# A change to a kernel

A Trainium2 kernel in raw Bass. Each change is traced through the code before it is run; then its result is given, and at the end why.

## The inputs

From the reference program:

~~~python
kernel_name = 'mk_cond_seq_d1_seqx_r4_6f64ac'
~~~

The reference program's inputs, by name, type and shape:

~~~text
x: float32 [64, 64, 256]
itok_B_0_2: int32 [64]
L0_cond_w1_nr: float32 [256, 256]
L0_cond_b1_nr: float32 [256]
L0_cond_w2_nr: float32 [256, 256]
L0_cond_b2_nr: float32 [256]
L0_cond_w1_tsr: float32 [256, 256]
L0_cond_b1_tsr: float32 [256]
L0_cond_w2_tsr: float32 [256, 256]
L0_cond_b2_tsr: float32 [256]
L0_cond_w1_sr: float32 [256, 512]
L0_cond_b1_sr: float32 [512]
L0_cond_w2_sr: float32 [512, 256]
L0_cond_b2_sr: float32 [256]
L0_cond_w3_sr: float32 [256, 256]
L0_cond_b3_sr: float32 [256]
L0_cond_gamma: float32 [256]
L0_cond_beta: float32 [256]
~~~

## The kernel

This version passes the check below. Parts that the changes do not touch are left out, as marked.

~~~python
from contextlib import ExitStack
import concourse.bass as bass
from concourse import mybir
ALU = mybir.AluOpType
ACT = mybir.ActivationFunctionType
AX = mybir.AxisListType
F32 = mybir.dt.float32
F32R = mybir.dt.float32r
I32 = mybir.dt.int32
U32 = mybir.dt.uint32
P = 128
EPS = 1e-5
NONE, SR, TSR, NR, HALF_TSR, HALF_NR, EMPTY = range(7)
ROUTES = 4
def build_cond_mlp(nc, x, cond, w1_nr, b1_nr, w2_nr, b2_nr, w1_tsr, b1_tsr, w2_tsr, b2_tsr,
                   w1_sr, b1_sr, w2_sr, b2_sr, w3_sr, b3_sr, gamma, beta, out):
    B, T, H = x.shape
    KT = H // P
    HT = w1_sr.shape[1] // P
    PER = 512 // T
    TT = PER * T // P
    ROWS = P // PER
    SLOTS = B // PER + ROUTES - 2
    GROUPS = SLOTS + 1
    MIN_GROUPS = B // PER
    NROWS = B * ROWS
    PLACES = SLOTS * PER
    POOL_TT = TT - 1
    HPER, HTT, HROWS = PER // 2, TT // 2, 2 * ROWS
    HNROWS = B * HROWS
    FAR = 1024.0
    assert KT == 2 and HT == 4 and TT * ROWS == T and TT == 4 and B % PER == 0
    with ExitStack() as ctx:
        def sb(name, shape, dt=F32):
            return ctx.enter_context(nc.sbuf_tensor(name, shape, dt))
        def sem(name):
            return ctx.enter_context(nc.semaphore(name))
# ... lines 38 to 44 left out
        wf_hi = sb("wf_hi", [P, ROUTES * KT * H], F32R)
        wf_lo = sb("wf_lo", [P, ROUTES * KT * H], F32R)
        bias_rows = sb("bias_rows", [16, P])
        bias_cols = sb("bias_cols", [P, 16])
        bf_raw = sb("bf_raw", [2, ROUTES * H])
        bf_round = sb("bf_round", [2, ROUTES * H], F32R)
        bf_parts = sb("bf_parts", [P, ROUTES * H], F32R)
        bias_b = sb("bias_b", [P, ROUTES * H])
# ... lines 53 to 56 left out
        ident = sb("ident", [P, P])
# ... lines 58 to 65 left out
        before = sb("before", [B, ROUTES])
# ... lines 67 to 85 left out
        base = sb("base", [B, 1])
# ... lines 87 to 92 left out
        slot_id = sb("slot_id", [B, GROUPS])
# ... lines 94 to 105 left out
        ends = sb("ends", [1, ROUTES + 2])
        ended = sb("ended", [1, GROUPS, ROUTES + 2])
# ... lines 108 to 122 left out
        def psum(name, banks):
            return ctx.enter_context(nc.psum_tensor(name, [P, banks, 512], F32))
# ... lines 125 to 130 left out
        w_in = [sem(f"w_in{i}") for i in range(7)]
        rows_in = sem("rows_in")
        bf_in = sem("bf_in")
        bias_in = sem("bias_in")
        seeded = sem("seeded")
        bcast_in = sem("bcast_in")
        consts = sem("consts")
        pool_step = sem("pool_step")
        zeroed = sem("zeroed")
        dve_step = sem("dve_step")
        own_done = sem("own_done")
        counts_ps = sem("counts_ps")
        place_done = sem("place_done")
        rows_ps = sem("rows_ps")
        load_idx_done = sem("load_idx_done")
        store_idx_done = sem("store_idx_done")
        at_place_done = sem("at_place_done")
        places_ps = sem("places_ps")
        place_tab_done = sem("place_tab_done")
# ... lines 150 to 157 left out
        wf_lo_done = sem("wf_lo_done")
# ... lines 159 to 184 left out
        ORDER_CONSTS, CONSTS = 10, 17
        WARM = 10
        EARLY = 3
        HID = 6
        SHORT, SHORT_STEP = (4, 6), (4, 2)
        def w_part(raw, src, hi, lo):
            return raw, src.rearrange("(k p) n -> p k n", p=P), hi, lo
        def w1_part(lo, hi, src):
            return w_part(w1_raw[:, :, lo:hi], src, w1_hi[:, :, lo:hi], w1_lo[:, :, lo:hi])
        def wf_part(n, route, src):
            cols = slice(route * KT * H, (route + 1) * KT * H)
            return w_part(wf_raw[:, n], src, wf_hi[:, cols].rearrange("p (k n) -> p k n", k=KT),
                          wf_lo[:, cols].rearrange("p (k n) -> p k n", k=KT))
        W_L1 = [w1_part(0, 512, w1_sr), w_part(w2_raw[:, :, :], w2_sr, w2_hi[:, :, :], w2_lo[:, :, :]),
                w1_part(512, 768, w1_tsr), w1_part(768, 1024, w1_nr)]
        W_F = [wf_part(0, SR, w3_sr), wf_part(1, TSR, w2_tsr), wf_part(2, NR, w2_nr)]
        L1_COL = {SR: 0, TSR: 512, NR: 768}
        L1_WAIT = {SR: 1, TSR: 3, NR: 4}
        def upto_x(g):
            return g + 2
# ... lines 205 to 211 left out
        def spread(row, tiles):
            return row[:, :].rearrange("p (a h) -> p a h", a=1).broadcast_to([P, tiles, H])
        def load_classes(eng, name):
            regs = [eng.alloc_register(f"{name}{s}") for s in range(GROUPS)]
            eng.load(regs, cls_tab[0:1, 0:GROUPS])
            return [eng.snap(r, min_val=0, max_val=EMPTY) for r in regs]
        def load_places(eng, regs, row, first, hi):
            eng.load(regs, place_tab[0:1, row, first:first + len(regs)])
            return [eng.snap(r, min_val=0, max_val=hi) for r in regs]
        def store_part(eng, seq_regs, taken_regs, g, first):
            eng.wait_ge(place_tab_done, 1)
            taken = load_places(eng, taken_regs, 1, g * PER + first, 1)
            seqs = load_places(eng, seq_regs, 0, g * PER + first, B - 1)
            eng.wait_ge(o_pool, g + 1)
            eng.wait_ge(o_dve, 2 * (g + 1))
            for j in range(PER // 2):
                rows = slice((first + j) * ROWS, (first + j + 1) * ROWS)
                eng.dma_start(out[bass.ds(seqs[j], 1), :, :].rearrange("a (q t) h -> (a q) t h", t=TT),
                              xs[g][rows, :, :], cond=(taken[j] > 0)).then_inc(stored_last, 16)
        def store_half_part(eng, seq_regs, taken_regs, g, first):
            eng.wait_ge(place_tab_done, 1)
            taken = load_places(eng, taken_regs[0:HPER // 2], 1, PLACES + first, 1)
            seqs = load_places(eng, seq_regs[0:HPER // 2], 0, PLACES + first, B - 1)
            eng.wait_ge(o_dve, 2 * (g + 1))
            for j in range(HPER // 2):
                rows = slice((first + j) * HROWS, (first + j + 1) * HROWS)
                eng.dma_start(out[bass.ds(seqs[j], 1), :, :].rearrange("a (q t) h -> (a q) t h", t=HTT),
                              xs_half[rows, :, :], cond=(taken[j] > 0)).then_inc(stored_last, 16)
        def each_step(eng, cls, step, half, finish):
            def end(s):
                with eng.If(cls[s] < EMPTY):
                    half(s)
                with eng.Else():
                    finish(s - 1)
# ... lines 246 to 278 left out
                    half_part(n)
                with eng.Else():
                    pass
        @block.sync
        def _(sp):
            sp.dma_start(cond_col[:, :], cond.rearrange("(b a) -> b a", a=1)).then_inc(cond_in, 16)
            for i in (0, 1):
                sp.dma_start(W_L1[i][0], W_L1[i][1]).then_inc(w_in[i], 16)
            sp.dma_start(W_F[0][0], W_F[0][1]).then_inc(w_in[4], 16)
            sp.wait_ge(zeroed, 2)
            for r, b in ((SR, b3_sr), (TSR, b2_tsr), (NR, b2_nr)):
                sp.dma_start(bf_raw[:, r * H:(r + 1) * H], b.rearrange("(a n) -> a n", a=1).broadcast_to([2, H])
                             ).then_inc(bf_in, 16)
            for dst, b in ((gamma_b, gamma), (beta_b, beta)):
                sp.dma_start(dst[:, :], b.rearrange("(a n) -> a n", a=1).broadcast_to([P, H])
                             ).then_inc(bcast_in, 16)
            sp.wait_ge(x_loaded[0], 16)
            for i in (2, 3):
                sp.dma_start(W_L1[i][0], W_L1[i][1]).then_inc(w_in[i], 16)
            for i in (1, 2):
                sp.dma_start(W_F[i][0], W_F[i][1]).then_inc(w_in[4 + i], 16)
            for r, b in ((SR, b3_sr), (TSR, b2_tsr), (NR, b2_nr)):
                sp.dma_start(bias_b[:, r * H:(r + 1) * H], b.rearrange("(a n) -> a n", a=1).broadcast_to([P, H])
                             ).then_inc(bias_in, 16)
            sp.wait_ge(tab_done, 1)
            cls = load_classes(sp, "sp_cls")
            seq_regs = [sp.alloc_register(f"sp_seq{j}") for j in range(PER // 2)]
            taken_regs = [sp.alloc_register(f"sp_taken{j}") for j in range(PER // 2)]
            def sp_finish(g):
                store_part(sp, seq_regs, taken_regs, g - 1, 0)
                for s in range(g + 1):
                    if s != g - 1:
                        sp.wait_ge(stored[s], 16)
            def sp_half(g):
                store_half_part(sp, seq_regs, taken_regs, g, 0)
                sp.sem_inc(stored_last, 16 * (PER - HPER))
                for s in range(g):
                    sp.wait_ge(stored[s], 16)
            each_step(sp, cls, lambda s: None, sp_half, sp_finish)
            sp.wait_ge(stored_last, 16 * PER)
        @block.gpsimd
        def _(pool):
            nc.gpsimd.iota(route_id[:, :], [[-1, ROUTES]], base=NR, channel_multiplier=0,
                           allow_small_or_imprecise_dtypes=True).then_inc(consts, 1)
            nc.gpsimd.memset(ones_b[:, :], 1.0).then_inc(consts, 1)
            nc.gpsimd.memset(tri[:, :], 1.0).then_inc(pool_step, 1)
            nc.gpsimd.memset(bias_rows[:, :], 0.0).then_inc(zeroed, 1)
            pool.wait_ge(pool_step, 1)
            nc.gpsimd.affine_select(out=tri[:, :], in_=tri[:, :], compare_op=ALU.is_ge, fill=0.0,
                                    base=-1, pattern=[[1, B]], channel_multiplier=-1).then_inc(consts, 1)
            for first, n, base_at in ((0, TSR, 0), (TSR, 1, HPER), (NR, ROUTES - NR, 0)):
                nc.gpsimd.iota(steps_of[:, first:first + n, :], [[0, n], [PER, PER]], base=base_at,
                               channel_multiplier=0, allow_small_or_imprecise_dtypes=True).then_inc(consts, 1)
            nc.gpsimd.iota(full[:, :], [[PER, PER]], base=PER, channel_multiplier=0,
                           allow_small_or_imprecise_dtypes=True).then_inc(consts, 1)
            nc.gpsimd.iota(slot_id[:, :], [[1, GROUPS]], base=0, channel_multiplier=0,
                           allow_small_or_imprecise_dtypes=True).then_inc(consts, 1)
            nc.gpsimd.iota(row_place[:, :], [[1, PER], [0, ROWS]], base=0, channel_multiplier=0,
                           allow_small_or_imprecise_dtypes=True).then_inc(consts, 1)
            nc.gpsimd.iota(row_val[:, :], [[0, PER], [1, ROWS]], base=-NROWS, channel_multiplier=ROWS,
                           allow_small_or_imprecise_dtypes=True).then_inc(consts, 1)
            nc.gpsimd.iota(minus_row[:, :], [[0, 1]], base=0, channel_multiplier=-1,
                           allow_small_or_imprecise_dtypes=True).then_inc(consts, 1)
            nc.gpsimd.memset(ident[:, :], 0.0).then_inc(pool_step, 1)
            pool.wait_ge(pool_step, 2)
            nc.gpsimd.affine_select(out=ident[:, :], in_=ident[:, :], compare_op=ALU.not_equal, fill=1.0,
                                    base=0, pattern=[[-1, P]], channel_multiplier=1).then_inc(consts, 1)
            nc.gpsimd.memset(bf_raw[:, NONE * H:(NONE + 1) * H], 0.0).then_inc(zeroed, 1)
            nc.gpsimd.memset(bias_b[:, NONE * H:(NONE + 1) * H], 0.0).then_inc(zeroed, 1)
            nc.gpsimd.iota(place_id[:, :], [[1, PLACES]], base=0, channel_multiplier=0,
                           allow_small_or_imprecise_dtypes=True).then_inc(consts, 1)
            nc.gpsimd.iota(seq_ones[:, 0:1], [[0, 1]], base=0, channel_multiplier=1,
                           allow_small_or_imprecise_dtypes=True).then_inc(consts, 1)
            nc.gpsimd.memset(seq_ones[:, 1:2], 1.0).then_inc(consts, 1)
            nc.gpsimd.iota(half_row_place[:, :], [[1, HPER], [0, HROWS]], base=0, channel_multiplier=0,
                           allow_small_or_imprecise_dtypes=True).then_inc(consts, 1)
            nc.gpsimd.iota(half_row_val[:, :], [[0, HPER], [1, HROWS]], base=-HNROWS, channel_multiplier=HROWS,
                           allow_small_or_imprecise_dtypes=True).then_inc(consts, 1)
            nc.gpsimd.memset(half[:, :], -0.5).then_inc(pool_step, 1)
            x_rows = x.rearrange("b (q t) h -> (b q) (t h)", t=TT)
            out_rows = out.rearrange("b (q t) h -> (b q) (t h)", t=TT)
            half_x_rows = x.rearrange("b (q t) h -> (b q) (t h)", t=HTT)
            def gather(s):
                nc.gpsimd.indirect_dma_start(
                    out=xs[s][:, :, :].rearrange("p t h -> p (t h)"), out_offset=None, in_=x_rows,
                    in_offset=bass.IndirectOffsetOnAxis(ap=load_idx[:, s:s + 1], axis=0)
                ).then_inc(x_loaded[s], 16)
            none = slice(NONE * KT * H, (NONE + 1) * KT * H)
            for w in (wf_hi, wf_lo):
                nc.gpsimd.memset(w[:, none].bitcast(F32), 0.0).then_inc(wf_lo_done, 1)
            pool.wait_ge(load_idx_done, 1)
            for s in range(EARLY):
                gather(s)
            pool.wait_ge(w_lo_done, 2)
            for i, (raw, _, hi, lo) in enumerate(W_F):
                pool.wait_ge(wf_hi_done, i + 1)
                nc.gpsimd.tensor_tensor(lo.rearrange("p k n -> p (k n)"), raw.rearrange("p k n -> p (k n)"),
                                        hi.bitcast(F32).rearrange("p k n -> p (k n)"), ALU.subtract
                                        ).then_inc(wf_lo_done, 1)
            for s in range(EARLY, SLOTS):
                gather(s)
            pool.wait_ge(half_idx_done, 1)
            nc.gpsimd.indirect_dma_start(
                out=xs_half[:, :, :].rearrange("p t h -> p (t h)"), out_offset=None, in_=half_x_rows,
                in_offset=bass.IndirectOffsetOnAxis(ap=half_load_idx[:, 0:1], axis=0)).then_inc(half_loaded, 16)
            pool.wait_ge(bcast_in, 16 * 2)
            pool.wait_ge(pool_step, 3)
            pool.wait_ge(tab_done, 1)
            cls = load_classes(pool, "pool_cls")
            last_row = pool.alloc_register("last_row")
            pool.reg_mov(last_row, NROWS - 1)
            def root(g, n=TT):
                pool.wait_ge(mv_done, g + 1)
                nc.gpsimd.tensor_tensor(rstd[:, g, 0:n], var_eps[:, g, 0:n], half[:, 0:n], ALU.pow
                                        ).then_inc(rstd_step, 1)
            def shifted(g):
                pool.wait_ge(rstd_step, g + 1)
                nc.gpsimd.tensor_tensor(shift[:, g, :], rstd[:, g, :], neg_mean[:, g, :], ALU.mult
                                        ).then_inc(rstd_done, 1)
            def times_gamma(g, n, z_count):
                tiles = xs[g][:, 0:n, :]
                pool.wait_ge(z_done, TT * g + z_count)
                nc.gpsimd.tensor_tensor(tiles, tiles, spread(gamma_b, n), ALU.mult).then_inc(gam_pool, 1)
            def plus_beta(g, n):
                tiles = xs[g][:, 0:n, :]
                pool.wait_ge(gam_pool, g + 1)
                nc.gpsimd.tensor_tensor(tiles, tiles, spread(beta_b, n), ALU.add).then_inc(o_pool, 1)
            def scatter(g, last):
                if g == 0:
                    pool.wait_ge(store_idx_done, 1)
                if not last:
                    pool.wait_ge(o_pool, g + 1)
                pool.wait_ge(o_dve, 2 * (g + 1))
                nc.gpsimd.indirect_dma_start(
                    out=out_rows, out_offset=bass.IndirectOffsetOnAxis(ap=store_idx[:, g:g + 1], axis=0),
                    in_=xs[g][:, :, :].rearrange("p t h -> p (t h)"), in_offset=None,
                    bounds_check=last_row, oob_is_err=False).then_inc(stored[g], 16)
            def pool_group(g):
                if g > 0:
                    times_gamma(g - 1, POOL_TT, TT)
                root(g)
                shifted(g)
                if g > 0:
                    plus_beta(g - 1, POOL_TT)
                    scatter(g - 1, False)
            def pool_step_of(s):
                if s > 0:
                    pool_group(s - 1)
            def pool_finish(g):
                root(g)
                times_gamma(g - 1, 2, 2)
                plus_beta(g - 1, 2)
                scatter(g, True)
            def pool_half(g):
                times_gamma(g - 2, 2, TT)
                plus_beta(g - 2, 2)
                root(g - 1)
                scatter(g - 2, False)
                root(g, HTT)
                scatter(g - 1, True)
            each_step(pool, cls, pool_step_of, pool_half, pool_finish)
        @block.scalar
        def _(act):
            act.wait_ge(zeroed, 1)
            for row, b in ((4 * SR, b1_sr), (4 * TSR, b1_tsr), (4 * NR, b1_nr), (14, b2_sr)):
                n = b.shape[0] // P
                act.dma_start(bias_rows[row:row + n, :], b.rearrange("(m p) -> m p", p=P)).then_inc(rows_in, 16)
            act.wait_ge(consts, CONSTS)
            nc.scalar.activation(warm[:, :], ident[0:1, 0:1], ACT.Gelu)
            nc.scalar.activation(ident_r[:, :], ident[:, :], ACT.Copy).then_inc(ident_done, 1)
            def w_high(i):
                act.wait_ge(w_in[i], 16)
                nc.scalar.activation(W_L1[i][2], W_L1[i][0], ACT.Copy).then_inc(w_hi_done, 1)
            def wf_high(i):
                act.wait_ge(w_in[4 + i], 16)
                nc.scalar.activation(W_F[i][2], W_F[i][0], ACT.Copy).then_inc(wf_hi_done, 1)
            def other_routes():
                for i in (2, 3):
                    w_high(i)
                for i in (1, 2):
                    wf_high(i)
            def x_high(g):
                act.wait_ge(xT_ready, upto_x(g))
                nc.scalar.activation(x_hi[g % 2][:, :, :], ps_x[:, :, :], ACT.Copy).then_inc(x_hi_done, 1)
            def x_high_half(g):
                act.wait_ge(xT_ready, upto_x(g))
                nc.scalar.activation(x_hi[g % 2][:, :, 0:HTT * P], ps_x[:, :, 0:HTT * P], ACT.Copy
                                     ).then_inc(x_hi_done, 1)
            def seed(g):
                if g == 0:
                    act.wait_ge(zeroed, 3)
                    act.wait_ge(bias_in, 16 * 3)
                else:
                    act.wait_ge(y_done, g)
                b_at = act.snap(cls[g].with_bounds(max_val=NR) * H)
                nc.scalar.activation(
                    ps_f[:, :, :].rearrange("p b (t h) -> p (b t) h", t=2),
                    bias_b[:, bass.ds(b_at, H)].rearrange("p (a h) -> p a h", a=1).broadcast_to([P, TT, H]),
                    ACT.Copy).then_inc(seeded, 1)
            def gelu(bank, hi, bias, nth, count):
                act.wait_ge(mm_ready, nth)
                nc.scalar.activation(hi, bank, ACT.Gelu, bias=bias)
                nc.scalar.activation(bank, bank, ACT.Gelu, bias=bias).then_inc(gelu_done, count)
            def z(g, t, dst):
                nc.scalar.activation(dst, xs[g][:, t, :], ACT.Identity, bias=shift[:, g, t:t + 1],
                                     scale=rstd[:, g, t:t + 1]).then_inc(z_done, 1)
            def normed(g):
                act.wait_ge(rstd_done, g + 1)
                if g > 0:
                    act.wait_ge(o_dve, 2 * g)
                z(g, TT - 1, ps_z[:, 0, 0:H])
                for t in range(TT - 1):
                    z(g, t, xs[g][:, t, :])
            def normed_shared(g):
                act.wait_ge(rstd_done, g + 1)
                act.wait_ge(o_dve, 2 * g)
                for t in (2, 3):
                    z(g, t, ps_z[:, 0, (t - 2) * H:(t - 1) * H])
                for t in (0, 1):
                    z(g, t, xs[g][:, t, :])
            def normed_second(g):
                act.wait_ge(rstd_done, g + 1)
                for t in range(TT):
                    z(g, t, xs[g][:, t, :] if t < 2 else ps_a[0][:, 0, (t - 2) * H:(t - 1) * H])
            seq_regs = [act.alloc_register(f"act_seq{j}") for j in range(PER // 2)]
            taken_regs = [act.alloc_register(f"act_taken{j}") for j in range(PER // 2)]
            w_high(0)
            w_high(1)
            wf_high(0)
            act.wait_ge(bf_in, 16 * 3)
            nc.scalar.activation(bf_round[:, :], bf_raw[:, :], ACT.Copy).then_inc(bf_rounded, 1)
            act.wait_ge(bias_done, 1)
            act.wait_ge(tab_done, 1)
            cls = load_classes(act, "act_cls")
            for kt in range(KT):
                act.wait_ge(xT_ready, kt + 1)
                nc.scalar.activation(x_hi[0][:, kt, :], ps_x[:, kt, :], ACT.Copy).then_inc(x_hi_done, 1)
            def act_step(s):
                f = f_hi[s % 2]
# ... lines 518 to 544 left out
            def act_finish(g):
                normed_second(g - 1)
                store_part(act, seq_regs, taken_regs, g - 1, PER // 2)
            def act_half(g):
                f = f_hi[g % 2]
                bias_at = act.snap((cls[g].with_bounds(min_val=HALF_TSR, max_val=HALF_NR) - 2) * 4)
                for m in range(2):
                    gelu(ps_a[m][:, 0, 0:HTT * P], f[:, m, 0:HTT * P], bias_cols[:, bass.ds(bias_at + m, 1)],
                         HID * g + SHORT[m], SHORT_STEP[m])
                normed_shared(g - 2)
                store_half_part(act, seq_regs, taken_regs, g, HPER // 2)
            each_step(act, cls, act_step, act_half, act_finish)
        @block.vector
        def _(dve):
            step = [0]
            def chain(ins):
                step[0] += 1
                ins.then_inc(dve_step, 1)
                dve.wait_ge(dve_step, step[0])
            nc.vector.memset(zeros[:, :], 0.0)
            nc.vector.memset(bf_parts[:, :].bitcast(F32), 0.0)
            nc.vector.memset(ones2[:, :].bitcast(F32), 1.0)
            nc.vector.memset(warm_x[:, :].bitcast(F32), 1.0)
            dve.wait_ge(cond_in, 16)
            chain(nc.vector.tensor_scalar(key[:, :], cond_col[:, :].bitcast(U32), float(NR), None, ALU.min))
            dve.wait_ge(consts, ORDER_CONSTS)
            nc.vector.tensor_scalar(own[:, :], route_id[:, :], key[:, 0:1], None, ALU.is_equal
                                    ).then_inc(own_done, 1)
            nc.vector.tensor_scalar(before[:, :], route_id[:, :], key[:, 0:1], None, ALU.is_gt)
            nc.vector.tensor_scalar(tsr_far[:, :], key[:, :], float(NR - TSR), FAR, ALU.is_equal, ALU.mult
                                    ).then_inc(dve_step, 1)
            step[0] += 1
            dve.wait_ge(own_done, 1)
            dve.wait_ge(counts_ps, 1)
            nc.vector.tensor_tensor(rank_of[:, :], ranks_pt, own[:, :], ALU.mult).then_inc(dve_step, 1)
            nc.vector.tensor_tensor(
                over[:, :, :], counts_pt.rearrange("b (r a) -> b r a", a=1).broadcast_to([B, ROUTES, PER]),
                steps_of[:, :, :], ALU.is_gt).then_inc(dve_step, 1)
            step[0] += 2
            dve.wait_ge(dve_step, step[0] - 1)
            nc.vector.tensor_reduce(rank[:, :], rank_of[:, :], AX.X, ALU.add).then_inc(dve_step, 1)
            dve.wait_ge(dve_step, step[0])
            nc.vector.tensor_tensor(
                over_before[:, :, :], over[:, :, :],
                before[:, :].rearrange("b (r a) -> b r a", a=1).broadcast_to([B, ROUTES, PER]), ALU.mult
            ).then_inc(dve_step, 1)
            nc.vector.tensor_scalar(past_tsr[:, :], over[:, TSR, :], 0.0, tsr_far[:, 0:1], ALU.is_equal, ALU.mult
                                    ).then_inc(dve_step, 1)
            step[0] += 3
            dve.wait_ge(dve_step, step[0] - 2)
            nc.vector.tensor_scalar(passed[:, 0, :], full[:, :], rank[:, 0:1], None, ALU.is_le).then_inc(dve_step, 1)
            dve.wait_ge(dve_step, step[0])
            nc.vector.scalar_tensor_tensor(out=passed[:, 1, :], in0=steps_of[:, 0, :], scalar=rank[:, 0:1],
                                           in1=past_tsr[:, :], op0=ALU.is_le, op1=ALU.mult).then_inc(dve_step, 1)
            nc.vector.tensor_reduce(base[:, :], over_before[:, :, :], AX.XY, ALU.add).then_inc(dve_step, 1)
            step[0] += 3
            dve.wait_ge(dve_step, step[0] - 1)
            chain(nc.vector.tensor_reduce(nth[:, :], passed[:, :, :], AX.XY, ALU.add))
            chain(nc.vector.scalar_tensor_tensor(out=in_place[:, :], in0=nth[:, :], scalar=-float(PER),
                                                 in1=rank[:, :], op0=ALU.mult, op1=ALU.add))
            nc.vector.tensor_scalar(in_slot[:, :], slot_id[:, 0:SLOTS], base[:, 0:1], nth[:, 0:1],
                                    ALU.subtract, ALU.is_equal).then_inc(place_done, 1)
            nc.vector.scalar_tensor_tensor(out=row_at[:, :], in0=row_place[:, :], scalar=in_place[:, 0:1],
                                           in1=row_val[:, :], op0=ALU.is_equal, op1=ALU.mult
                                           ).then_inc(place_done, 1)
            nc.vector.tensor_reduce(kinds[:, 0:NR], over[:, 0:NR, :], AX.X, ALU.add).then_inc(dve_step, 1)
            nc.vector.tensor_copy(cnt[:, :], counts_pt).then_inc(dve_step, 1)
            step[0] += 2
            dve.wait_ge(rows_ps, 1)
            nc.vector.tensor_scalar(load_idx[:, :], rows_pt, float(NROWS), float(NROWS - 1), ALU.add, ALU.min
                                    ).then_inc(load_idx_done, 1)
            nc.vector.tensor_scalar(store_idx[:, :], rows_pt, float(NROWS), None, ALU.add
                                    ).then_inc(store_idx_done, 1)
            dve.wait_ge(dve_step, step[0])
            chain(nc.vector.tensor_scalar(kinds[:, HALF_TSR:HALF_TSR + 1], kinds[:, TSR:TSR + 1], float(PER),
                                          cnt[:, TSR:TSR + 1], ALU.mult, ALU.is_lt))
            chain(nc.vector.tensor_scalar(nr_slack[:, :], kinds[:, HALF_TSR:HALF_TSR + 1], -float(HPER), float(HPER),
                                          ALU.mult, ALU.add))
            chain(nc.vector.tensor_scalar(over_nr[:, :], steps_of[:, 0, :], nr_slack[:, 0:1], cnt[:, NR:NR + 1],
                                          ALU.add, ALU.is_lt))
            chain(nc.vector.tensor_reduce(kinds[:, NR:NR + 1], over_nr[:, :], AX.X, ALU.add))
            chain(nc.vector.tensor_scalar(kinds[:, HALF_NR:HALF_NR + 1], kinds[:, NR:NR + 1], float(PER),
                                          cnt[:, NR:NR + 1], ALU.mult, ALU.is_lt))
            chain(nc.vector.tensor_tensor_scan(ends[:, :], kinds[0:1, :], zeros[:, :], 0.0, ALU.add, ALU.add))
            for r in range(ROUTES + 2):
                nc.vector.tensor_scalar(ended[:, :, r], slot_id[0:1, :], ends[:, r:r + 1], None, ALU.is_ge
                                        ).then_inc(dve_step, 1)
            step[0] += ROUTES + 2
            dve.wait_ge(dve_step, step[0])
            chain(nc.vector.tensor_reduce(cls_f[:, :], ended[:, :, :], AX.X, ALU.add))
            nc.vector.tensor_copy(cls_tab[:, :], cls_f[:, :]).then_inc(tab_done, 1)
            dve.wait_ge(rows_t, 1)
            nc.vector.tensor_copy(bias_cols[:, :], bias_pt).then_inc(bias_done, 1)
            def half_rows():
                dve.wait_ge(half_rows_ps, 1)
                nc.vector.tensor_scalar(half_load_idx[:, :], half_rows_pt, float(HNROWS), float(HNROWS - 1),
                                        ALU.add, ALU.min).then_inc(half_idx_done, 1)
            def w_low(i):
                dve.wait_ge(w_hi_done, i + 1)
                nc.vector.tensor_tensor(W_L1[i][3], W_L1[i][0], W_L1[i][2].bitcast(F32), ALU.subtract
                                        ).then_inc(w_lo_done, 1)
            def x_low(g):
                dve.wait_ge(x_hi_done, upto_x(g))
                nc.vector.tensor_tensor(x_lo[g % 2][:, :, :], ps_x[:, :, :], x_hi[g % 2][:, :, :].bitcast(F32),
                                        ALU.subtract).then_inc(x_lo_done, 1)
            def x_low_half(g):
                dve.wait_ge(x_hi_done, upto_x(g))
                nc.vector.tensor_tensor(x_lo[g % 2][:, :, 0:HTT * P], ps_x[:, :, 0:HTT * P],
                                        x_hi[g % 2][:, :, 0:HTT * P].bitcast(F32), ALU.subtract
                                        ).then_inc(x_lo_done, 1)
            def low(bank, hi, lo, nth, count):
                dve.wait_ge(gelu_done, nth)
                nc.vector.tensor_tensor(lo, bank, hi.bitcast(F32), ALU.subtract).then_inc(low_done, count)
            def moment_tiles(bank, n):
                return bank[:, 0, H:H + 2 * n].rearrange("p (t c) -> p t c", c=2)
            def whole_y(g):
                dve.wait_ge(f_ready, 2 * g + 2)
                nc.vector.tensor_tensor(xs[g][:, :, :], ps_f[:, :, :].rearrange("p b (t h) -> p (b t) h", t=2),
                                        xs[g][:, :, :], ALU.add).then_inc(y_done, 1)
                dve.wait_ge(y_done, g + 1)
                for t in range(TT):
                    nc.vector.bn_stats(stats[:, t, :], xs[g][:, t, :]).then_inc(bn_done, 1)
            def last_y(g):
                for b in range(2):
                    dve.wait_ge(f_ready, 2 * g + b + 1)
                    for t in range(2):
                        nc.vector.bn_stats(stats[:, 2 * b + t, :], ps_x[:, b, t * H:(t + 1) * H]
                                           ).then_inc(bn_done, 1)
            def moments(g, bank, n=TT):
                mv = moment_tiles(bank, n)
                dve.wait_ge(bn_done, TT * g + n)
                for t in range(n):
                    nc.vector.bn_aggr(mv[:, t, :], stats[:, t, :]).then_inc(agg_step, 1)
                dve.wait_ge(agg_step, TT * g + n)
                nc.vector.tensor_scalar(neg_mean[:, g, 0:n], mv[:, :, 0], -1.0, None, ALU.mult)
                nc.vector.tensor_scalar(var_eps[:, g, 0:n], mv[:, :, 1], EPS, None, ALU.add).then_inc(mv_done, 1)
            def gamma_beta(g, tiles, out_tiles, n, z_count):
                dve.wait_ge(z_done, TT * g + z_count)
                nc.vector.tensor_tensor(tiles, tiles, spread(gamma_b, n), ALU.mult).then_inc(gam_dve, 1)
                dve.wait_ge(gam_dve, g + 1)
                nc.vector.tensor_tensor(out_tiles, tiles, spread(beta_b, n), ALU.add).then_inc(o_dve, 2)
            def gamma_beta_one(g):
                gamma_beta(g, ps_z[:, :, 0:H], xs[g][:, TT - 1:TT, :], 1, 1)
            def gamma_beta_two(g):
                gamma_beta(g, ps_a[0][:, 0, :].rearrange("p (t h) -> p t h", t=2), xs[g][:, 2:TT, :], 2, TT)
            def gamma_beta_shared(g):
                gamma_beta(g, ps_z[:, 0, :].rearrange("p (t h) -> p t h", t=2), xs[g][:, 2:TT, :], 2, 2)
            def middle(g):
                whole_y(g)
                if g > 0:
                    dve.wait_ge(z_done, TT * (g - 1) + 1)
                moments(g, ps_z)
            def times_gamma_first(g, tile, n, done):
                for t in range(n):
                    nc.vector.scalar_tensor_tensor(out=tile(t), in0=tile(t), scalar=neg_mean[:, g, t:t + 1],
                                                   in1=gamma_b[:, :], op0=ALU.add, op1=ALU.mult).then_inc(done, 1)
            def root_and_beta(g, tile, out_tile, n, done):
                dve.wait_ge(rstd_step, g + 1)
                for t in range(n):
                    dve.wait_ge(done, t + 1)
                    ins = nc.vector.scalar_tensor_tensor(out=out_tile[:, t, :], in0=tile(t),
                                                         scalar=rstd[:, g, t:t + 1], in1=beta_b[:, :],
                                                         op0=ALU.mult, op1=ALU.add)
                ins.then_inc(o_dve, 2)
            def final(g):
                def tile(t):
                    return ps_x[:, t // 2, (t % 2) * H:(t % 2 + 1) * H]
                last_y(g)
                moments(g, ps_b)
                dve.wait_ge(mv_done, g + 1)
                times_gamma_first(g, tile, TT, u_last)
                gamma_beta_two(g - 1)
                root_and_beta(g, tile, xs[g], TT, u_last)
            def dve_half(g):
                f, f_l = f_hi[g % 2], f_lo[g % 2]
                def next_tile(t):
                    return ps_x[:, t // 2, (t % 2) * H:(t % 2 + 1) * H]
                def half_tile(t):
                    return ps_f[:, 0, t * H:(t + 1) * H]
                def next_stats(b):
                    dve.wait_ge(f_ready, 2 * (g - 1) + b + 1)
                    for t in (2 * b, 2 * b + 1):
                        nc.vector.bn_stats(stats[:, t, :], next_tile(t)).then_inc(bn_done, 1)
# ... lines 728 to 735 left out
                times_gamma_first(g - 1, next_tile, TT, u_next)
                dve.wait_ge(f_ready, 2 * g + 1)
                for t in range(HTT):
                    nc.vector.bn_stats(stats[:, t, :], half_tile(t)).then_inc(bn_done, 1)
                moments(g, ps_b, HTT)
                root_and_beta(g - 1, next_tile, xs[g - 1], TT, u_next)
                dve.wait_ge(mv_done, g + 1)
                times_gamma_first(g, half_tile, HTT, u_last)
                root_and_beta(g, half_tile, xs_half, HTT, u_last)
            w_low(0)
            nc.vector.scalar_tensor_tensor(out=place[:, :], in0=base[:, :], scalar=float(PER), in1=rank[:, :],
                                           op0=ALU.mult, op1=ALU.add).then_inc(dve_step, 1)
            nc.vector.tensor_scalar(near[:, :], nth[:, :], FAR / 2, None, ALU.is_lt).then_inc(dve_step, 1)
            nc.vector.tensor_tensor(own_kind[:, :], own[:, :], kinds[:, 0:ROUTES], ALU.mult).then_inc(dve_step, 1)
            step[0] += 3
            dve.wait_ge(consts, CONSTS)
            dve.wait_ge(dve_step, step[0])
            nc.vector.tensor_scalar(at_place[:, 0:PLACES], place_id[:, :], place[:, 0:1], near[:, 0:1],
                                    ALU.is_equal, ALU.mult).then_inc(at_place_done, 1)
            chain(nc.vector.tensor_reduce(own_full[:, :], own_kind[:, :], AX.X, ALU.add))
            chain(nc.vector.scalar_tensor_tensor(out=half_place[:, :], in0=own_full[:, :], scalar=-float(PER),
                                                 in1=rank[:, :], op0=ALU.mult, op1=ALU.add))
            nc.vector.tensor_scalar(at_place[:, PLACES:PLACES + HPER], place_id[:, 0:HPER], half_place[:, 0:1], None,
                                    ALU.is_equal).then_inc(at_place_done, 1)
            nc.vector.scalar_tensor_tensor(out=half_row_at[:, :], in0=half_row_place[:, :], scalar=half_place[:, 0:1],
                                           in1=half_row_val[:, :], op0=ALU.is_equal, op1=ALU.mult
                                           ).then_inc(half_place_done, 1)
            for kt in range(KT):
                dve.wait_ge(x_hi_done, kt + 1)
                nc.vector.tensor_tensor(x_lo[0][:, kt, :], ps_x[:, kt, :], x_hi[0][:, kt, :].bitcast(F32),
                                        ALU.subtract).then_inc(x_lo_done, 1)
            w_low(1)
            dve.wait_ge(tab_done, 1)
            half_rows()
            cls = load_classes(dve, "dve_cls")
            def bias_parts():
                dve.wait_ge(bf_rounded, 1)
                nc.vector.scalar_tensor_tensor(out=bf_parts[0:2, :], in0=bf_round[:, :].bitcast(F32),
                                               scalar=minus_row[:, 0:1], in1=bf_raw[:, :], op0=ALU.mult, op1=ALU.add
                                               ).then_inc(bf_done, 1)
            def norm_part(s):
                if s == 0:
                    bias_parts()
                if s == 1:
                    dve.wait_ge(places_ps, 1)
                    nc.vector.tensor_copy(place_tab[:, :, :], places_pt).then_inc(place_tab_done, 1)
                if s >= 1:
                    middle(s - 1)
                if s == 2:
                    dve.wait_ge(bcast_in, 16 * 2)
                if s >= 2:
                    gamma_beta_one(s - 2)
# ... lines 788 to 814 left out
        def _(pe):
# ... lines 816 to 824 left out
            def transpose_x(g):
                pe.wait_ge(x_loaded[g], 16)
                for kt in range(KT):
                    for t in range(TT):
                        mm = nc.tensor.transpose(ps_x[:, kt, t * P:(t + 1) * P],
                                                 xs[g][:, t, kt * P:(kt + 1) * P], ident[:, :])
                    if g == 0 or kt == KT - 1:
                        mm.then_inc(xT_ready, 1)
            def transpose_half(g):
                pe.wait_ge(half_loaded, 16)
                for kt in range(KT):
                    for t in range(HTT):
                        mm = nc.tensor.transpose(ps_x[:, kt, t * P:(t + 1) * P],
                                                 xs_half[:, t, kt * P:(kt + 1) * P], ident[:, :])
                mm.then_inc(xT_ready, 1)
            def next_x(g):
                pe.wait_ge(x_lo_done, upto_x(g))
                transpose_x(g + 1)
            def layer1(cols, g, bank, count, tokens=TT * P):
                xh, xl, dst = x_hi[g % 2][:, :, 0:tokens], x_lo[g % 2][:, :, 0:tokens], bank[:, 0, 0:tokens]
                for kt in range(KT):
                    if g == 0:
                        pe.wait_ge(x_hi_done, kt + 1)
                    nc.tensor.matmul(dst, w1_lo[:, kt, cols], xh[:, kt, :], start=(kt == 0), stop=False)
                    nc.tensor.matmul(dst, w1_hi[:, kt, cols], xh[:, kt, :], start=False, stop=False)
                for kt in range(KT):
                    if g == 0:
                        pe.wait_ge(x_lo_done, kt + 1)
                    mm = nc.tensor.matmul(dst, w1_hi[:, kt, cols], xl[:, kt, :], start=False, stop=(kt == KT - 1))
                mm.then_inc(mm_ready, count)
            def l1_cols(route, m):
                return slice(L1_COL[route] + m * P, L1_COL[route] + (m + 1) * P)
# ... lines 857 to 873 left out
            def short_first(route, g):
                pe.wait_ge(w_lo_done, L1_WAIT[route])
                for m in range(2):
                    if g > 0:
                        pe.wait_ge(low_done, HID * (g - 1) + SHORT[m])
                    layer1(l1_cols(route, m), g, ps_a[m], SHORT_STEP[m])
                    if g == 0 and m == 0:
                        next_x(0)
            def last_layer(g):
                if g == 0:
                    pe.wait_ge(wf_lo_done, 2 + len(W_F))
                    pe.wait_ge(bf_done, 1)
                pe.wait_ge(gelu_done, HID * g + HID)
                pe.wait_ge(seeded, g + 1)
                f_at = pe.snap(cls[g].with_bounds(max_val=NR) * (KT * H))
                for b in range(2):
                    last_products(g, ps_f, f_at, b, True)
            def bias_of(route):
                b_at = pe.snap(route * H)
                return bf_parts[:, bass.ds(b_at, H)].rearrange("p (a h) -> p a h", a=1).broadcast_to([P, 2, H])
# ... lines 894 to 896 left out
                def product(stationary, weights, t, kt, last):
                    return nc.tensor.matmul(ps[:, b, t * H:(t + 1) * H],
                                            stationary[:, kt, (2 * b + t) * P:(2 * b + t + 1) * P],
                                            weights[:, bass.ds(f_at + kt * H, H)], start=False, stop=last,
                                            skip_group_check=onto)
# ... lines 902 to 908 left out
            def bias_and_x(g, ps, bias, b):
                xh, xl = x_hi[g % 2], x_lo[g % 2]
                nc.tensor.matmul(ps[:, b, :].rearrange("p (t h) -> p t h", t=2), ones2[:, :], bias,
                                 start=True, stop=False)
                for t in range(2):
                    toks = slice((2 * b + t) * P, (2 * b + t + 1) * P)
                    for kt in range(KT):
                        dst = ps[:, b, t * H + kt * P:t * H + (kt + 1) * P]
                        nc.tensor.matmul(dst, xl[:, kt, toks], ident_r[:, :], start=False, stop=False)
                        nc.tensor.matmul(dst, xh[:, kt, toks], ident_r[:, :], start=False, stop=False)
            def last_layer_and_x(g, ps, route, banks):
                f_at = pe.snap(route * (KT * H))
                bias = bias_of(route)
                pe.wait_ge(ident_done, 1)
                for b in range(banks):
                    bias_and_x(g, ps, bias, b)
                pe.wait_ge(gelu_done, HID * g + HID)
                for b in range(banks):
                    last_products(g, ps, f_at, b)
            def next_to_last(g):
                route = cls[g].with_bounds(max_val=NR)
                f_at = pe.snap(route * (KT * H))
                bias = bias_of(route)
                pe.wait_ge(ident_done, 1)
                pe.wait_ge(gelu_done, HID * g + HID)
                for b in range(2):
                    bias_and_x(g, ps_x, bias, b)
                    last_products(g, ps_x, f_at, b)
            def last_group(g):
                last_layer_and_x(g, ps_x, cls[g].with_bounds(max_val=NR), 2)
            def half_first(route, g):
                pe.wait_ge(w_lo_done, L1_WAIT[route])
                for m in range(2):
                    pe.wait_ge(low_done, HID * (g - 1) + SHORT[m])
                    layer1(l1_cols(route, m), g, ps_a[m], SHORT_STEP[m], HTT * P)
            def half_group(g):
                route = cls[g].with_bounds(min_val=HALF_TSR, max_val=HALF_NR) - 2
                pe.wait_ge(x_lo_done, upto_x(g))
                with pe.If(cls[g] < HALF_NR):
                    half_first(TSR, g)
                with pe.Else():
                    half_first(NR, g)
                next_to_last(g - 1)
                pe.wait_ge(y_done, g - 1)
                last_layer_and_x(g, ps_f, route, 1)
# ... lines 954 to 968 left out
                            pe.wait_ge(low_done, HID * g + kt + 1)
                        mm = nc.tensor.matmul(dst, w2_hi[:, kt, cols], h_lo[:, kt, :], start=False,
                                              stop=(kt == HT - 1))
                    mm.then_inc(mm_ready, 1)
            for i in range(WARM):
                nc.tensor.matmul(ps_f[:, i % 2, :], ones2[:, :], warm_x[:, :], start=True, stop=True)
            pe.wait_ge(bias_done, 1)
            pe.wait_ge(tab_done, 1)
            cls = load_classes(pe, "pe_cls")
            transpose_x(0)
            pe.wait_ge(at_place_done, 2)
            nc.tensor.matmul(places_pt[:, 0, :], seq_ones[:, 0:1], at_place[:, :], start=True, stop=True)
            nc.tensor.matmul(places_pt[:, 1, :], seq_ones[:, 1:2], at_place[:, :], start=True, stop=True
                             ).then_inc(places_ps, 1)
            pe.wait_ge(half_place_done, 1)
            nc.tensor.matmul(half_rows_pt, half_row_at[:, :], seq_ones[:, 1:2], start=True, stop=True
                             ).then_inc(half_rows_ps, 1)
            def pe_step(s):
                if s > 0:
                    pe.wait_ge(x_lo_done, upto_x(s))
                    if_next(pe, cls, s, transpose_x, transpose_half)
                with pe.If(cls[s] < TSR):
                    long_first(s)
                with pe.Else():
                    with pe.If(cls[s] < NR):
                        short_first(TSR, s)
                    with pe.Else():
                        short_first(NR, s)
                if s > 0:
                    last_layer(s - 1)
                with pe.If(cls[s] < TSR):
                    long_second(s)
            each_step(pe, cls, pe_step, half_group, last_group)
INPUTS = ["x", "itok_B_0_2"] + ["L0_cond_" + n for n in (
    "w1_nr", "b1_nr", "w2_nr", "b2_nr", "w1_tsr", "b1_tsr", "w2_tsr", "b2_tsr",
    "w1_sr", "b1_sr", "w2_sr", "b2_sr", "w3_sr", "b3_sr", "gamma", "beta")]
def kernel(**inputs):
# ... lines 1006 to 1010 left out
    for name in INPUTS:
        a = np.ascontiguousarray(inputs[name])
        arrays[f"{name}_dram"] = a
        args.append(nc.dram_tensor(f"{name}_dram", a.shape, mybir.dt.from_np(a.dtype), kind="ExternalInput").ap())
    args.append(nc.dram_tensor("out_dram", inputs["x"].shape, F32, kind="ExternalOutput").ap())
# ... lines 1016 to 1019 left out
~~~

## The check

Each version is built for the chip and then run in the instruction-level simulator with its race detector on. The run must end, and the outputs must be finite and agree with the reference within bounds. A version can fail by a data race, a semaphore race, a deadlock, NaN or inf, wrong values, a read of memory that it has not written, or a refusal by the build. The simulator fills memory that was never written with NaN and refuses most reads of bytes that still belong to an earlier tile.

## Change 1, to the kernel above

~~~diff
--- before.py
+++ after.py
@@ -339,12 +339,6 @@
                            allow_small_or_imprecise_dtypes=True).then_inc(consts, 1)
             nc.gpsimd.iota(minus_row[:, :], [[0, 1]], base=0, channel_multiplier=-1,
                            allow_small_or_imprecise_dtypes=True).then_inc(consts, 1)
-            nc.gpsimd.memset(ident[:, :], 0.0).then_inc(pool_step, 1)
-            pool.wait_ge(pool_step, 2)
-            nc.gpsimd.affine_select(out=ident[:, :], in_=ident[:, :], compare_op=ALU.not_equal, fill=1.0,
-                                    base=0, pattern=[[-1, P]], channel_multiplier=1).then_inc(consts, 1)
-            nc.gpsimd.memset(bf_raw[:, NONE * H:(NONE + 1) * H], 0.0).then_inc(zeroed, 1)
-            nc.gpsimd.memset(bias_b[:, NONE * H:(NONE + 1) * H], 0.0).then_inc(zeroed, 1)
             nc.gpsimd.iota(place_id[:, :], [[1, PLACES]], base=0, channel_multiplier=0,
                            allow_small_or_imprecise_dtypes=True).then_inc(consts, 1)
             nc.gpsimd.iota(seq_ones[:, 0:1], [[0, 1]], base=0, channel_multiplier=1,
@@ -354,7 +348,14 @@
                            allow_small_or_imprecise_dtypes=True).then_inc(consts, 1)
             nc.gpsimd.iota(half_row_val[:, :], [[0, HPER], [1, HROWS]], base=-HNROWS, channel_multiplier=HROWS,
                            allow_small_or_imprecise_dtypes=True).then_inc(consts, 1)
+            pool.wait_ge(own_done, 1)
+            nc.gpsimd.memset(ident[:, :], 0.0).then_inc(pool_step, 1)
+            pool.wait_ge(pool_step, 2)
+            nc.gpsimd.affine_select(out=ident[:, :], in_=ident[:, :], compare_op=ALU.not_equal, fill=1.0,
+                                    base=0, pattern=[[-1, P]], channel_multiplier=1).then_inc(consts, 1)
             nc.gpsimd.memset(half[:, :], -0.5).then_inc(pool_step, 1)
+            pool.wait_ge(place_done, 2)
+            nc.gpsimd.memset(bias_b[:, NONE * H:(NONE + 1) * H], 0.0).then_inc(zeroed, 1)
             x_rows = x.rearrange("b (q t) h -> (b q) (t h)", t=TT)
             out_rows = out.rearrange("b (q t) h -> (b q) (t h)", t=TT)
             half_x_rows = x.rearrange("b (q t) h -> (b q) (t h)", t=HTT)
@@ -363,9 +364,6 @@
                     out=xs[s][:, :, :].rearrange("p t h -> p (t h)"), out_offset=None, in_=x_rows,
                     in_offset=bass.IndirectOffsetOnAxis(ap=load_idx[:, s:s + 1], axis=0)
                 ).then_inc(x_loaded[s], 16)
-            none = slice(NONE * KT * H, (NONE + 1) * KT * H)
-            for w in (wf_hi, wf_lo):
-                nc.gpsimd.memset(w[:, none].bitcast(F32), 0.0).then_inc(wf_lo_done, 1)
             pool.wait_ge(load_idx_done, 1)
             for s in range(EARLY):
                 gather(s)
@@ -446,6 +444,11 @@
             act.wait_ge(consts, CONSTS)
             nc.scalar.activation(warm[:, :], ident[0:1, 0:1], ACT.Gelu)
             nc.scalar.activation(ident_r[:, :], ident[:, :], ACT.Copy).then_inc(ident_done, 1)
+            def none_zero(w):
+                nc.scalar.activation(
+                    w[:, NONE * KT * H:(NONE + 1) * KT * H].rearrange("p (a n) -> p a n", n=P),
+                    ident[:, :].rearrange("p (a n) -> p a n", a=1).broadcast_to([P, KT * H // P, P]),
+                    ACT.Copy, scale=0.0).then_inc(wf_lo_done, 1)
             def w_high(i):
                 act.wait_ge(w_in[i], 16)
                 nc.scalar.activation(W_L1[i][2], W_L1[i][0], ACT.Copy).then_inc(w_hi_done, 1)
@@ -502,7 +505,9 @@
                     z(g, t, xs[g][:, t, :] if t < 2 else ps_a[0][:, 0, (t - 2) * H:(t - 1) * H])
             seq_regs = [act.alloc_register(f"act_seq{j}") for j in range(PER // 2)]
             taken_regs = [act.alloc_register(f"act_taken{j}") for j in range(PER // 2)]
+            none_zero(wf_hi)
             w_high(0)
+            none_zero(wf_lo)
             w_high(1)
             wf_high(0)
             act.wait_ge(bf_in, 16 * 3)
@@ -561,6 +566,7 @@
                 step[0] += 1
                 ins.then_inc(dve_step, 1)
                 dve.wait_ge(dve_step, step[0])
+            nc.vector.memset(bf_raw[:, NONE * H:(NONE + 1) * H], 0.0).then_inc(zeroed, 1)
             nc.vector.memset(zeros[:, :], 0.0)
             nc.vector.memset(bf_parts[:, :].bitcast(F32), 0.0)
             nc.vector.memset(ones2[:, :].bitcast(F32), 1.0)
@@ -626,11 +632,10 @@
             chain(nc.vector.tensor_scalar(kinds[:, HALF_NR:HALF_NR + 1], kinds[:, NR:NR + 1], float(PER),
                                           cnt[:, NR:NR + 1], ALU.mult, ALU.is_lt))
             chain(nc.vector.tensor_tensor_scan(ends[:, :], kinds[0:1, :], zeros[:, :], 0.0, ALU.add, ALU.add))
-            for r in range(ROUTES + 2):
-                nc.vector.tensor_scalar(ended[:, :, r], slot_id[0:1, :], ends[:, r:r + 1], None, ALU.is_ge
-                                        ).then_inc(dve_step, 1)
-            step[0] += ROUTES + 2
-            dve.wait_ge(dve_step, step[0])
+            chain(nc.vector.tensor_tensor(
+                ended[:, :, :],
+                slot_id[0:1, :].rearrange("b (s r) -> b s r", r=1).broadcast_to([1, GROUPS, ROUTES + 2]),
+                ends[:, :].rearrange("b (s r) -> b s r", s=1).broadcast_to([1, GROUPS, ROUTES + 2]), ALU.is_ge))
             chain(nc.vector.tensor_reduce(cls_f[:, :], ended[:, :, :], AX.X, ALU.add))
             nc.vector.tensor_copy(cls_tab[:, :], cls_f[:, :]).then_inc(tab_done, 1)
             dve.wait_ge(rows_t, 1)
@@ -742,7 +747,6 @@
                 dve.wait_ge(mv_done, g + 1)
                 times_gamma_first(g, half_tile, HTT, u_last)
                 root_and_beta(g, half_tile, xs_half, HTT, u_last)
-            w_low(0)
             nc.vector.scalar_tensor_tensor(out=place[:, :], in0=base[:, :], scalar=float(PER), in1=rank[:, :],
                                            op0=ALU.mult, op1=ALU.add).then_inc(dve_step, 1)
             nc.vector.tensor_scalar(near[:, :], nth[:, :], FAR / 2, None, ALU.is_lt).then_inc(dve_step, 1)
@@ -760,6 +764,7 @@
             nc.vector.scalar_tensor_tensor(out=half_row_at[:, :], in0=half_row_place[:, :], scalar=half_place[:, 0:1],
                                            in1=half_row_val[:, :], op0=ALU.is_equal, op1=ALU.mult
                                            ).then_inc(half_place_done, 1)
+            w_low(0)
             for kt in range(KT):
                 dve.wait_ge(x_hi_done, kt + 1)
                 nc.vector.tensor_tensor(x_lo[0][:, kt, :], ps_x[:, kt, :], x_hi[0][:, kt, :].bitcast(F32),
@@ -975,7 +980,6 @@
             pe.wait_ge(bias_done, 1)
             pe.wait_ge(tab_done, 1)
             cls = load_classes(pe, "pe_cls")
-            transpose_x(0)
             pe.wait_ge(at_place_done, 2)
             nc.tensor.matmul(places_pt[:, 0, :], seq_ones[:, 0:1], at_place[:, :], start=True, stop=True)
             nc.tensor.matmul(places_pt[:, 1, :], seq_ones[:, 1:2], at_place[:, :], start=True, stop=True
@@ -983,6 +987,7 @@
             pe.wait_ge(half_place_done, 1)
             nc.tensor.matmul(half_rows_pt, half_row_at[:, :], seq_ones[:, 1:2], start=True, stop=True
                              ).then_inc(half_rows_ps, 1)
+            transpose_x(0)
             def pe_step(s):
                 if s > 0:
                     pe.wait_ge(x_lo_done, upto_x(s))
~~~

### Trace

**Step 1. The hunks, in order.**
- Pool: the `ident` block (`pool_step` 2, one `consts`) leaves its old place. So do the memsets of `bf_raw` (NONE columns) and `bias_b` (NONE columns), one `zeroed` each.
- Pool: after `half_row_val`, new `wait_ge(own_done, 1)`, then the `ident` block, the `half` memset, `wait_ge(place_done, 2)` and the `bias_b` memset.
- Pool: the memsets of the NONE parts of `wf_hi`, `wf_lo` (two `wf_lo_done`) go.
- Scalar: `none_zero(w)` defined, called for `wf_hi` and `wf_lo` around `w_high(0)`, one `wf_lo_done` each.
- Vector: memset of the `bf_raw` NONE columns becomes the first instruction, with `zeroed` +1.
- Vector: six `ended` compares become one `tensor_tensor` with two broadcasts.
- Vector: `w_low(0)` moves behind the `half_row_at` instruction.
- PE: `transpose_x(0)` moves behind the places and half-rows matmuls.

**Step 2. Does `consts` still mean the same at 10 and 17?** Pool increments: `route_id` 1, `ones_b` 2, `tri` 3, three `steps_of` 6, `full` 7, `slot_id` 8, `row_place` 9, `row_val` 10. The first ten are unchanged. Then `minus_row` 11, `place_id` 12, `seq_ones` 13 and 14, `half_row_place` 15, `half_row_val` 16, `ident` 17. The readers at `CONSTS`, Scalar's `ident` copy and Vector's `at_place`, still cover all of them. The initial PE lines, where `ident` may be read for the bias columns, are left out.

**Step 3. Can Pool's new waits close a cycle?** `own_done` comes from Vector after `cond_in` 16 and `consts` 10. Pool has given ten before its wait, and SP loads `cond_col` first. `place_done` 2 needs `counts_ps`, from a PE matmul in left-out lines. Even a PE wait for `consts` 17 is served, since `ident` is issued before `wait_ge(place_done, 2)`. Vector's path to `place_done` waits on nothing later in Pool. No printed cycle.

**Step 4. `pool_step`.** `tri` gives 1, the `ident` memset 2, the `half` memset 3. `wait_ge(pool_step, 2)` stands directly behind the second, and the third is issued behind that wait. `wait_ge(pool_step, 3)` still covers `half`. Values agree.

**Step 5. `zeroed`, all increments.** Before the change, Pool alone raised it: `bias_rows` 1, `bf_raw` 2, `bias_b` 3. After it there are two producers: Pool for `bias_rows` and `bias_b`, Vector for `bf_raw`. The waits are `act.wait_ge(zeroed, 1)`, `sp.wait_ge(zeroed, 2)` and, in `seed(0)`, `act.wait_ge(zeroed, 3)`.

Value 3: all three are in, whichever order.

Value 2: can `bias_rows` and `bias_b` meet it without `bf_raw`? `bias_b` follows `wait_ge(place_done, 2)`, which Vector raises long after its first memset. So the two are `bias_rows` and `bf_raw`. SP's DMAs write `bf_raw` columns from `SR * H` up, apart from the memset's columns anyway.

**Step 6. Value 1, by hand.** Scalar's first lines are `act.wait_ge(zeroed, 1)` and then `act.dma_start(bias_rows[row:row + n, :], ...)` four times. The bytes to be protected are those of Pool's `memset(bias_rows[:, :], 0.0)`. Vector starts with `nc.vector.memset(bf_raw[:, NONE * H:...], 0.0).then_inc(zeroed, 1)` and no wait in front: 256 elements on two partitions. Pool must get through an iota, the `ones_b` memset and the `tri` memset before `bias_rows`. The Trainium skill's big picture page says that the engines have their own instruction streams and meet only through semaphores. So `zeroed` can be 1 from Vector alone, and Scalar goes on. Nothing else printed orders Scalar's DMAs behind Pool's memset: the next Scalar wait, `consts` `CONSTS`, comes after the four DMAs.

**Step 7. What follows from that.** The wait for 1 can be met by either of two increments that nothing orders. The DMA writes of `bias_rows` rows 4 to 15 are then unordered with a memset over the same rows. If the memset lands later, biases become 0; the DMA's latency may hide that in values, but it is no order. The ambiguity sits at the wait itself, ahead of the DMA accesses.

**Step 8. `wf_lo_done`, now also with two producers.** Scalar gives 2 and Pool gives `len(W_F)` = 3. PE waits for `2 + len(W_F)` = 5, the total, so all five are needed. No ambiguity there.

**Step 9. `none_zero` operands.** The output slice is `KT * H` = 512 columns seen as [P, 4, 128]; the input is `ident` broadcast to [P, 4, 128] and scaled by 0.0, finite because `ident` holds 0 and 1. Scalar stands behind `wait_ge(consts, CONSTS)`. Both are SBUF, legal for Scalar, and the output is F32R as in the other high copies.

**Step 10. `ended`.** The output is [1, GROUPS, 6]; `slot_id` row 0 is broadcast along r and `ends` [1, 6] along s. Element (s, r) is slot s >= ends r, as before. `chain` adds one to `step[0]` for one increment, and the scan's own `chain` covers `ends`. The values match the six compares.

**Step 11. `w_low(0)` and `transpose_x(0)`.** Vector reaches `at_place_done` 2 and `half_place_done` needing only `consts` 17 and its own steps, so PE's matmuls do not depend on the transposes. Then `transpose_x(0)` feeds Scalar's `x_hi`, then Vector's `x_lo`. `w_low(0)` still needs `w_hi_done` 1, given by Scalar before its x copies. Pool's `wait_ge(w_lo_done, 2)` comes after the early gathers, so it does not hold back `x_loaded[0]`. This order closes. The bank aliases of `places_pt` are in left-out lines.

**Step 12. Weighing.** One fault stands: `act.wait_ge(zeroed, 1)` can be met by Vector's `bf_raw` increment or Pool's `bias_rows` increment. It is present on every schedule and is met before the unordered DMA writes that it would lead to. The forecast is a semaphore race, with a data race on `bias_rows` as the nearest alternative.

Verdict before the run: it fails with a semaphore race (chance of passing: 6 in 100).

### Result

The version failed with a semaphore race.

~~~text
SemaphoreRace: Activation (I-796) waits for semaphore $115 zeroed >= 1, which can be met by DVE (I-2160) (incremented it to 1) and also by Pool (I-515) (incremented it to 2): on hardware the wait may pass after either.
~~~

## Trying a fix

Step 6 found it: Activation I-796 is `act.wait_ge(zeroed, 1)` on $115, DVE I-2160 is the moved `bf_raw` memset, Pool I-515 the `bias_rows` memset. The Vector memset needs its own semaphore; Step 5's waits for 2 and 3 must follow.

~~~diff
--- before.py
+++ after.py
@@ -138,4 +138,5 @@
         pool_step = sem("pool_step")
         zeroed = sem("zeroed")
+        bf_zeroed = sem("bf_zeroed")
         dve_step = sem("dve_step")
         own_done = sem("own_done")
@@ -286,5 +287,5 @@
                 sp.dma_start(W_L1[i][0], W_L1[i][1]).then_inc(w_in[i], 16)
             sp.dma_start(W_F[0][0], W_F[0][1]).then_inc(w_in[4], 16)
-            sp.wait_ge(zeroed, 2)
+            sp.wait_ge(bf_zeroed, 1)
             for r, b in ((SR, b3_sr), (TSR, b2_tsr), (NR, b2_nr)):
                 sp.dma_start(bf_raw[:, r * H:(r + 1) * H], b.rearrange("(a n) -> a n", a=1).broadcast_to([2, H])
@@ -470,5 +471,5 @@
             def seed(g):
                 if g == 0:
-                    act.wait_ge(zeroed, 3)
+                    act.wait_ge(zeroed, 2)
                     act.wait_ge(bias_in, 16 * 3)
                 else:
@@ -567,5 +568,5 @@
                 ins.then_inc(dve_step, 1)
                 dve.wait_ge(dve_step, step[0])
-            nc.vector.memset(bf_raw[:, NONE * H:(NONE + 1) * H], 0.0).then_inc(zeroed, 1)
+            nc.vector.memset(bf_raw[:, NONE * H:(NONE + 1) * H], 0.0).then_inc(bf_zeroed, 1)
             nc.vector.memset(zeros[:, :], 0.0)
             nc.vector.memset(bf_parts[:, :].bitcast(F32), 0.0)
~~~

`zeroed` then has Pool alone as producer: `bias_rows` gives 1, `bias_b` gives 2. SP waits for `bf_zeroed` before the `bf_in` DMAs, which carry the memset's order on to Scalar's `bf_round`. The risks are one more semaphore, a left-out wait on `zeroed`, and a fault in the moved PE work that the first error hid. The mixed `wf_lo_done` is waited for only at its total of 5, so passing is likely. Chance of passing: 87 in 100.

The patched version passed the check.

The run confirms that the patched version builds and passes; it was not run on a chip. The patch cures the fault and keeps every move of the change, at the price of one semaphore. SP no longer waits for Pool's `bias_rows` memset, whose bytes its DMAs do not touch. The forecast's "only" for `wf_lo_done` rests on printed lines, and so does the claim that Pool alone raises `zeroed` after the patch. A semaphore of its own for the Vector memset was not the only repair: Vector could instead wait for `zeroed` 1 before that memset (not run). No run tested the other hunks alone.

## Why change 1 failed

The rule comes from the message: a wait that either of two unordered increments can meet may pass after either. Before the change, Pool alone raised `zeroed`, with `bias_rows` first, so value 1 meant that memset.

A chip could be harmed too. The Trainium skill's big picture page says that engines run in parallel and synchronize only through semaphores. A late memset would wipe loaded biases to 0 (not run).

The trace in hindsight. The trace's forecast was right, and by the true cause. Step 6 decided it, with Vector's unwaited increment against `act.wait_ge(zeroed, 1)`.

Step 7 is false in "rows 4 to 15": the DMAs write 4 to 7, 8 and 9, 12 and 13, 14 and 15, so ten rows; 10 and 11 are untouched, since `b1_tsr` has 256 entries.

Step 11 is false in "needing only `consts` 17 and its own steps": Vector also passes `cond_in`, `counts_ps`, `rows_ps` and `rows_t` first. The conclusion holds, as PE has already waited for `bias_done`.

Step 3 leaned on left-out PE lines, and step 11 left the bank aliases open; the patched version's pass supports both. The data race on `bias_rows` goes with the same repair.

To carry over. When an instruction that raises a semaphore moves to another engine and still raises the same one, check every wait below the total, the first one included. Each increment that a wait does not count, but that could meet it in place of one that it counts, must be ordered after that wait, or after the increments that it counts.
